# A change to a kernel

A Trainium2 kernel in raw Bass. Each change is traced through the code before it is run; then its result is given, and at the end why.

## The inputs

From the reference program:

~~~python
kernel_name = 'mk_seq_postln_d2_jaxref_r4_8a5948'
~~~

The reference program's inputs, by name, type and shape:

~~~text
L0_attn_x: float32 [4, 1024, 256]
L0_attn_Wq: float32 [256, 256]
L0_attn_Wk: float32 [256, 256]
L0_attn_Wv: float32 [256, 512]
L0_attn_Wg: float32 [256, 512]
L0_attn_Wgk1: float32 [256, 16]
L0_attn_Wgk2: float32 [16, 256]
L0_attn_bgk2: float32 [256]
L0_attn_Wo: float32 [512, 256]
L0_attn_rms_w: float32 [128]
L0_ffn_ln_gamma: float32 [256]
L0_ffn_ln_beta: float32 [256]
L0_ffn_router_w: float32 [8, 256]
L0_ffn_gate_up_w: float32 [8, 1536, 256]
L0_ffn_down_w: float32 [8, 256, 768]
L0_ffn_shared_gate_up_w: float32 [512, 256]
L0_ffn_shared_down_w: float32 [256, 256]
L1_attn_Wq: float32 [512, 256]
L1_attn_bq: float32 [512]
L1_attn_Wk: float32 [512, 256]
L1_attn_bk: float32 [512]
L1_attn_Wv: float32 [256, 256]
L1_attn_bv: float32 [256]
L1_attn_Wo: float32 [256, 256]
L1_attn_bo: float32 [256]
L1_attn_head_norm_w: float32 [16, 16]
L1_attn_lq1: float32 [16, 16]
L1_attn_lk1: float32 [16, 16]
L1_attn_lq2: float32 [16, 16]
L1_attn_lk2: float32 [16, 16]
L1_ffn_Wr: float32 [256, 8]
L1_ffn_Wi: float32 [8, 256, 256]
L1_ffn_Wo: float32 [8, 256, 256]
~~~

## The kernel

This version passes the check below. Parts that the changes do not touch are left out, as marked.

~~~python
from contextlib import ExitStack
import numpy as np
import concourse.bass as bass
from concourse import mybir
F32 = mybir.dt.float32
BF16 = mybir.dt.bfloat16
F32R = mybir.dt.float32r
I32 = mybir.dt.int32
U32 = mybir.dt.uint32
NT = 71
ALU = mybir.AluOpType
ACT = mybir.ActivationFunctionType
AX = mybir.AxisListType.X
class Op:
    def __init__(self, eng, fn, waits, step=1):
        self.eng, self.fn, self.waits, self.step = eng, fn, waits, step
        self.sem, self.value, self.marked = None, 0, False
def flat(x):
    out = []
    for y in x:
        if isinstance(y, (list, tuple)):
            out += flat(y)
        elif y is not None:
            out.append(y)
    return out
class Queues:
    ENGINES = ("pe", "dve", "act", "pool", "sp")
    def __init__(self, nc, ctx, ndma):
        self.q = {e: [] for e in self.ENGINES}
        self.sem = {e: ctx.enter_context(nc.semaphore(f"done_{e}")) for e in self.ENGINES}
        self.dsem = [ctx.enter_context(nc.semaphore(f"dma{i}")) for i in range(ndma)]
        self.dlast = [None] * ndma
        self.n = 0
        self.isem = [ctx.enter_context(nc.semaphore(f"idma{i}")) for i in range(64)]
        self.ilast = [None] * 64
        self.ni = 0
    def add(self, eng, fn, *waits):
        op = Op(eng, fn, flat(waits))
        op.sem = self.sem[eng]
        for w in op.waits:
            w.marked = True
        self.q[eng].append(op)
        return op
    def dma(self, eng, out, in_, *waits):
        k = self.n % len(self.dsem)
        self.n += 1
        waits = flat(waits) + ([self.dlast[k]] if self.dlast[k] else [])
        op = Op(eng, lambda e: e.dma_start(out, in_), waits, 16)
        op.sem, op.marked = self.dsem[k], True
        op.value = 16 + (self.dlast[k].value if self.dlast[k] else 0)
        for w in waits:
            w.marked = True
        self.dlast[k] = op
        self.q[eng].append(op)
        return op
    def idma(self, out, out_off, in_, in_off, *waits):
        k = self.ni % len(self.isem)
        self.ni += 1
        waits = flat(waits) + ([self.ilast[k]] if self.ilast[k] else [])
        op = Op("pool", lambda e: e.indirect_dma_start(out, out_off, in_, in_off), waits, 16)
        op.sem, op.marked = self.isem[k], True
        op.value = 16 + (self.ilast[k].value if self.ilast[k] else 0)
        for w in waits:
            w.marked = True
        self.ilast[k] = op
        self.q["pool"].append(op)
        return op
    def last(self):
        out = [d for d in self.dlast + self.ilast if d]
        for e in self.ENGINES:
            own = [o for o in self.q[e] if o.step == 1]
            if own:
                out.append(own[-1])
        return out
    def barrier(self):
        end = self.last()
        for e in self.ENGINES:
            self.q[e].append(Op(e, None, [o for o in end]))
        for o in end:
            o.marked = True
    def emit(self, nc, ctx):
        for e in self.ENGINES:
            n = 0
            for o in self.q[e]:
                if o.step == 1 and o.fn and o.marked:
                    n += 1
                    o.value = n
        block = ctx.enter_context(nc.Block())
        heads = dict(pe=block.tensor, dve=block.vector, act=block.scalar, pool=block.gpsimd, sp=block.sync)
        for name in self.ENGINES:
            ops = self.q[name]
            def body(e, ops=ops):
                seen = {}
                for o in ops:
                    for w in o.waits:
                        k = id(w.sem)
                        if seen.get(k, 0) < w.value:
                            e.wait_ge(w.sem, w.value)
                            seen[k] = w.value
                    if o.fn:
                        ins = o.fn(e)
                        if o.marked and o.step:
                            ins.then_inc(o.sem, o.step)
            heads[name](body)
def program(nc, A, out, stages=9, dbg=None):
    with ExitStack() as ctx:
        def sb(name, shape, dt=F32, c=ctx):
            return c.enter_context(nc.sbuf_tensor(name, shape, dt))
        Q = Queues(nc, ctx, 40)
        PS = ctx.enter_context(nc.psum_tensor("PS", [128, 8, 512], F32))
        def pe(fn, *w): return Q.add("pe", fn, *w)
        def dve(fn, *w): return Q.add("dve", fn, *w)
        def act(fn, *w): return Q.add("act", fn, *w)
        def pool(fn, *w): return Q.add("pool", fn, *w)
        def mm(o, l, r, start=True, stop=True, w=(), skip=False):
            return pe(lambda e: e.matmul(o, l, r, start=start, stop=stop, skip_group_check=skip), *w)
        def tr(o, i, w=()):
            n = i.shape[0]
            return pe(lambda e: e.transpose(o, i, IDN[0:n, 0:n]), *w)
        def load(name, dst, src, *w, eng="sp"):
            return Q.dma(eng, dst, src, *w)
        def split(hi, lo, src, e1, e2, *w):
            a = e1(lambda e: e.activation(hi, src, ACT.Copy) if e1 is act else e.tensor_copy(hi, src), *w)
            return [a, e2(lambda e: e.tensor_tensor(lo, src, hi.bitcast(F32), ALU.subtract), a, *w)]
        def mm3(o, lh, ll, rh, rl, start, stop, w=()):
            mm(o, lh, rh, start, False, w)
            mm(o, lh, rl, False, False)
            return mm(o, ll, rh, False, stop)
        banks = [(k, []) for k in range(8)]
        def take():
            return banks.pop(0)
        def give(k, *ops):
            banks.append((k, flat(ops)))
        IDN = sb("IDN", [128, 128])
        EPS = sb("EPS", [128, 4])
        ST = sb("ST", [128, 4, 6])
        MV = sb("MV", [128, 4, 2])
        LV = sb("LV", [128, 4])
        RS = sb("RS", [128, 4])
        IREV = sb("IREV", [128, 8])
        GT = [sb(f"GT{i}", [128, 32]) for i in range(2)]
        PI = [sb(f"PI{i}", [128, 32], U32) for i in range(2)]
        XS_D = nc.dram_tensor("xs_sorted", (128 * NT, 256), F32, kind="Internal").ap()
        YS_D = nc.dram_tensor("ys_sorted", (128 * NT, 256), F32, kind="Internal").ap()
        XR_D = nc.dram_tensor("x_resid", (128, 32, 256), F32, kind="Internal").ap()
        l_eps = Q.dma("sp", EPS[:], A["c_eps"])
        l_idn = Q.dma("sp", IDN[:], A["c_idn"])
        l_irev = Q.dma("sp", IREV[:], A["c_irev"])
        def rsqrt(dst, src, tmp, scale, epscol, *w):
            a = act(lambda e: e.activation(tmp, src, ACT.Ln, bias=EPS[:, epscol:epscol + 1], scale=scale), l_eps, *w)
            return act(lambda e: e.activation(dst, tmp, ACT.Exp, scale=-0.5), a)
        ln_state = {"free": []}
        def layernorm(tiles, outs, *w):
            ops = []
            for i, t in enumerate(tiles):
                a = dve(lambda e, i=i, t=t: e.bn_stats(ST[:, i, :], t), *w, ln_state["free"])
                ops.append(a)
            for i in range(len(tiles)):
                a = dve(lambda e, i=i: e.bn_aggr(MV[:, i, :], ST[:, i, :]), ops[i])
            n = len(tiles)
            r = rsqrt(RS[:, 0:n], MV[:, 0:n, 1], LV[:, 0:n], 1.0, 0, a)
            res = []
            for i, (t, o) in enumerate(zip(tiles, outs)):
                res.append(dve(lambda e, i=i, t=t, o=o: e.tensor_scalar(
                    o, t, MV[:, i, 0:1], RS[:, i:i + 1], ALU.subtract, ALU.mult), r))
            ln_state["free"] = [res[-1]]
            return res
        cA = ExitStack()
        NALL = sb("NALL", [128, 32, 256], F32, cA)
        LGA = sb("LGA", [128, 32, 8], F32, cA)
# ... lines 171 to 174 left out
        with ExitStack() as c1:
            s1 = lambda n, s, d=F32: sb(n, s, d, c1)
            WQ, WK = s1("WQ", [128, 2, 256]), s1("WK", [128, 2, 256])
            WV, WG = s1("WV", [128, 2, 512]), s1("WG", [128, 2, 512])
            W1 = s1("W1", [128, 2, 16])
            W2 = s1("W2", [128, 256])
            WO = s1("WO", [128, 4, 256])
            RMS = s1("RMS", [128, 512])
            GAM, BET = s1("GAM", [128, 256]), s1("BET", [128, 256])
            SGU, SDN = s1("SGU", [128, 2, 512]), s1("SDN", [128, 2, 256])
            RW = s1("RW", [128, 2, 8])
            TRI = s1("TRI", [128, 128])
            MSK = s1("MSK", [128, 128], I32)
            XTS = [s1(f"XTS{i}", [128, 2, 4, 128]) for i in range(2)]
            XS = [s1(f"XS{i}", [128, 4, 256]) for i in range(2)]
            NTT = s1("NTT", [128, 2, 4, 128])
            XG = s1("XG", [128, 512])
            GA, GE, GG = s1("GA", [128, 1024]), s1("GE", [128, 1024]), s1("GG", [128, 1024])
            EP, EM = s1("EP", [128, 2, 512]), s1("EM", [128, 2, 512])
            QG = s1("QG", [128, 2, 2, 512])
            KD, KG = s1("KD", [128, 2, 512]), s1("KG", [128, 2, 512])
            KZ = s1("KZ", [128, 2, 4, 256])
            V = s1("V", [128, 4, 512])
            AT = s1("AT", [128, 16, 128])
            SG = s1("SG", [128, 4, 512])
            Y = s1("Y", [128, 4, 512])
            YT = s1("YT", [128, 16, 128])
            S = s1("S", [128, 2, 2, 4, 128])
            SQ = s1("SQ", [128, 128])
            HS = s1("HS", [128, 2, 512])
            SU = s1("SU", [128, 2, 512])
            SS, SL, SR = s1("SS", [128, 16]), s1("SL", [128, 16]), s1("SR", [128, 16])
            lx, lxs = {}, {}
            def load_x(t, *w):
                lx[t] = Q.dma("sp", XTS[t % 2][:].rearrange("p k b s -> p (k b) s"), A["xt"][t], *w)
                lxs[t] = Q.dma("sp", XS[t % 2][:], x_in[:, :, t, :], *w)
            l_w1 = Q.dma("sp", W1[:], A["wgk1"])
# ... lines 212 to 232 left out
                        NALL[:, 0:min(8, NT - 8 * c), :], z_na) for c in range((NT + 7) // 8)]
            f = {k: [] for k in "xg ga ge gg ep em qg kd kg kz v at sg y yt sr ntt hs su".split()}
            s_ready = [z_s] * 8
            s_read = [[] for _ in range(8)]
            xts_read = {}
            G = {}
            def explog():
                act(lambda e: e.preload_act_table_set("natural_log_exp_and_others"))
            def a1(t):
                XTt = XTS[t % 2]
                xt = [XTt[:, k] for k in range(2)]
                bt = lambda k: PS[:, k, :].rearrange("p (b s) -> p b s", b=4)
                g_ = G[t] = {}
                kb, fr = take()
                mm(PS[0:16, kb, :].rearrange("p (b s) -> p b s", b=4), W1[:, 0, :], xt[0], True, False, [fr, lx[t], l_w1])
                a = mm(PS[0:16, kb, :].rearrange("p (b s) -> p b s", b=4), W1[:, 1, :], xt[1], False, True)
                xg = act(lambda e, kb=kb: e.activation(XG[0:16, :], PS[0:16, kb, :], ACT.Copy), a, z_xg, f["xg"])
                give(kb, xg)
                qk = []
                for W, l in ((WQ, l_q), (WK, l_k)):
                    for h in range(2):
                        kb, fr = take()
                        mm(bt(kb), W[:, 0, 128 * h:128 * h + 128], xt[0], True, False, [fr, l])
                        qk.append((kb, mm(bt(kb), W[:, 1, 128 * h:128 * h + 128], xt[1], False, True)))
                g2 = []
                explog()
                for p in range(2):
                    kb, fr = take()
                    for j in range(2):
                        b = 2 * p + j
                        a = mm(PS[:, kb, 256 * j:256 * j + 256], XG[:, 128 * b:128 * b + 128], W2[:],
                               True, True, [fr, xg, l_w2])
                    f["xg"] = [a]
                    c0 = 512 * p
                    z1 = act(lambda e, kb=kb, c0=c0: e.activation(GA[:, c0:c0 + 512], PS[:, kb, :], ACT.Abs), a, f["ga"])
                    z2 = act(lambda e, c0=c0: e.activation(GE[:, c0:c0 + 512], GA[:, c0:c0 + 512], ACT.Exp, scale=-1.0), z1, f["ge"])
                    z3 = act(lambda e, c0=c0: e.activation(GA[:, c0:c0 + 512], GE[:, c0:c0 + 512], ACT.Ln, bias=EPS[:, 2:3]), z2, l_eps)
                    z4 = dve(lambda e, kb=kb, c0=c0: e.scalar_tensor_tensor(
                        out=GG[:, c0:c0 + 512], in0=PS[:, kb, :], scalar=0.0, in1=GA[:, c0:c0 + 512],
                        op0=ALU.min, op1=ALU.subtract), z3, f["gg"])
                    give(kb, z4)
                    g2.append(z4)
                f["ga"], f["ge"] = g2, [z3]
                vr = []
                for b in range(4):
                    kb, fr = take()
                    mm(PS[:, kb, :], xt[0][:, b, :], WV[:, 0, :], True, False, [fr, l_v])
                    a = mm(PS[:, kb, :], xt[1][:, b, :], WV[:, 1, :], False, True)
                    a = act(lambda e, kb=kb, b=b: e.activation(V[:, b, :], PS[:, kb, :], ACT.Copy), a, f["v"])
                    give(kb, a)
                    vr.append(a)
                g_.update(qk=qk, g2=g2, vr=vr)
            def a1g(t):
                XTt = XTS[t % 2]
                sgr = []
                for b in range(4):
                    kb, fr = take()
                    mm(PS[:, kb, :], XTt[:, 0, b, :], WG[:, 0, :], True, False, [fr, l_g])
                    a = mm(PS[:, kb, :], XTt[:, 1, b, :], WG[:, 1, :], False, True)
                    xts_read[t] = [a]
                    a = act(lambda e, kb=kb, b=b: e.activation(SG[:, b, :], PS[:, kb, :], ACT.Silu), a, f["sg"])
                    give(kb, a)
                    a = pool(lambda e, b=b: e.tensor_tensor(SG[:, b, :], SG[:, b, :], RMS[:], ALU.mult), a, l_rms)
                    sgr.append(a)
                G[t]["sgr"] = sgr
            def a2(t):
                g_ = G[t]
                qk, g2 = g_["qk"], g_["g2"]
                qgr, kdr, kgr = [], [], []
                for h in range(2):
                    kb, fr = take()
                    for b in range(4):
                        a = mm(PS[:, kb, 128 * b:128 * b + 128], GG[:, 256 * b + 128 * h:256 * b + 128 * h + 128], TRI[:],
                               True, True, [fr, g2, l_tri])
                    e1 = act(lambda e, kb=kb, h=h: e.activation(EP[:, h, :], PS[:, kb, :], ACT.Exp), a, f["ep"])
                    e2 = act(lambda e, kb=kb, h=h: e.activation(EM[:, h, :], PS[:, kb, :], ACT.Exp, scale=-1.0), a, f["em"])
                    give(kb, e2)
                    f["gg"] = [a]
                    kq, mq = qk[h]
                    for hh in range(2):
                        r = slice(64 * hh, 64 * hh + 64)
                        a = dve(lambda e, r=r, h=h, hh=hh, kq=kq: e.scalar_tensor_tensor(
                            out=QG[r, h, hh, :], in0=PS[r, kq, :], scalar=0.125, in1=EP[r, h, :],
                            op0=ALU.mult, op1=ALU.mult), e1, mq, z_qg, f["qg"])
                    give(kq, a)
                    qgr.append(a)
                    kk, mk = qk[2 + h]
                    a = dve(lambda e, h=h, kk=kk: e.tensor_tensor(KD[:, h, :], PS[:, kk, :], EM[:, h, :], ALU.mult), e2, mk, f["kd"])
                    give(kk, a)
                    kdr.append(a)
                    lastc = EP[:, h, :].rearrange("p (c s) -> p c s", s=64)[:, :, 63:64].to_broadcast([128, 8, 64])
                    a = pool(lambda e, h=h, lastc=lastc: e.tensor_tensor(
                        KG[:, h, :].rearrange("p (c s) -> p c s", s=64), KD[:, h, :].rearrange("p (c s) -> p c s", s=64),
                        lastc, ALU.mult), a, e1, f["kg"])
                    kgr.append(a)
                f["em"] = kdr
                g_.update(qgr=qgr, kdr=kdr, kgr=kgr)
            def a3(t):
                g_ = G[t]
                qgr, kdr, kgr = g_["qgr"], g_["kdr"], g_["kgr"]
                atr = []
                for h in range(2):
                    for p in range(2):
                        kb, fr = take()
                        for j in range(2):
                            b = 2 * p + j
                            a = mm(PS[:, kb, 256 * j:256 * j + 256].rearrange("p (h s) -> p h s", h=2),
                                   KD[:, h, 128 * b:128 * b + 128], QG[:, h, :, 128 * b:128 * b + 128],
                                   True, True, [fr, qgr, kdr])
                        dst = AT[:].rearrange("p (b g) s -> p b g s", b=4)[:, 2 * p:2 * p + 2, 2 * h:2 * h + 2, :]
                        for j in range(2):
                            a2_ = dve(lambda e, kb=kb, j=j, dst=dst: e.copy_predicated(
                                dst[:, j], MSK[:].unsqueeze(1).to_broadcast([128, 2, 128]),
                                PS[:, kb, 256 * j:256 * j + 256].rearrange("p (h s) -> p h s", h=2)),
                                a, z_at, l_msk, f["at"])
                        give(kb, a2_)
                        atr.append(a2_)
                f["kd"] = [a, kgr]
                kzr = []
                for p in range(2):
                    kb, fr = take()
                    for j in range(2):
                        for h in range(2):
                            b = 2 * p + j
                            a = tr(PS[:, kb, 256 * j + 128 * h:256 * j + 128 * h + 128], KG[:, h, 128 * b:128 * b + 128],
                                   [fr, kgr, l_idn])
                    for c in range(2):
                        r = slice(64 * c, 64 * c + 64)
                        a2_ = act(lambda e, r=r, c=c, p=p, kb=kb: e.activation(
                            KZ[r, c, 2 * p:2 * p + 2, :], PS[r, kb, :].rearrange("p (b s) -> p b s", b=2), ACT.Copy), a, z_kz, f["kz"])
                    give(kb, a2_)
                    kzr.append(a2_)
                f["kg"] = [a]
                g_.update(atr=atr, kzr=kzr)
            def a4(t):
                g_ = G[t]
                atr, kzr, kgr, vr, sgr = (g_[k] for k in ("atr", "kzr", "kgr", "vr", "sgr"))
                ob = []
                for b in range(4):
                    kb, fr = take()
                    for hd in range(4):
                        a = mm(PS[:, kb, 128 * hd:128 * hd + 128], AT[:, 4 * b + hd, :], V[:, b, 128 * hd:128 * hd + 128],
                               hd == 0, False, [fr, atr, vr], skip=True)
                    ob.append(kb)
                f["at"] = [a]
                sk = {}
                oend = [None] * 4
                for c in range(2):
                    cur, nxt = c, 1 - c
                    for h in range(2):
                        kb, fr = take()
                        for b in range(4):
                            for hh in range(2):
                                hd = 2 * h + hh
                                a = mm(PS[64 * hh:64 * hh + 64, kb, 128 * b:128 * b + 128],
# ... lines 388 to 411 left out
                for b in range(4):
                    for hd in range(4):
                        i = 4 * b + hd
                        a = act(lambda e, b=b, hd=hd, i=i, kb=ob[b]: e.activation(
                            SQ[:], PS[:, kb, 128 * hd:128 * hd + 128], ACT.Square, accum_out=SS[:, i:i + 1]),
                            oend[b], a if i else f["sr"])
                r = rsqrt(SR[:], SS[:], SL[:], 1.0 / 128, 0, a, f["sr"])
                yr = []
# ... lines 420 to 430 left out
            def b1(t):
                g_ = G[t]
                yr = g_["yr"]
                ytr = []
                for b in range(4):
                    kb, fr = take()
                    for hd in range(4):
                        a = tr(PS[:, kb, 128 * hd:128 * hd + 128], Y[:, b, 128 * hd:128 * hd + 128], [fr, yr[b]])
                    a2_ = act(lambda e, b=b, kb=kb: e.activation(YT[:, 4 * b:4 * b + 4, :], PS[:, kb, :].rearrange("p (h s) -> p h s", h=4), ACT.Copy), a, f["yt"])
                    give(kb, a2_)
                    ytr.append(a2_)
                f["y"] = [a]
                g_["ytr"] = ytr
            def b2(t):
                g_ = G[t]
                ytr = g_["ytr"]
                xs_t = XS[t % 2]
                res = []
                for p in range(2):
                    kb, fr = take()
                    for j in range(2):
                        b = 2 * p + j
                        for hd in range(4):
                            a = mm(PS[:, kb, 256 * j:256 * j + 256], YT[:, 4 * b + hd, :], WO[:, hd, :], hd == 0, hd == 3,
                                   [fr, ytr[b], l_o])
                    a2_ = dve(lambda e, p=p, kb=kb: e.tensor_tensor(
                        xs_t[:, 2 * p:2 * p + 2, :], xs_t[:, 2 * p:2 * p + 2, :],
                        PS[:, kb, :].rearrange("p (b d) -> p b d", b=2), ALU.add), a, lxs[t])
                    give(kb, a2_)
                    res.append(a2_)
                f["yt"] = [a]
                xs = [xs_t[:, b, :] for b in range(4)]
                n1 = layernorm(xs, xs, res)
                n2 = layernorm(xs, [nav[:, b, t, :] for b in range(4)], n1, zx)
                a = pool(lambda e: e.tensor_tensor(nav[:, :, t, :], nav[:, :, t, :], GAM[:].unsqueeze(1).to_broadcast([128, 4, 256]), ALU.mult), n2, l_gam)
                a = pool(lambda e: e.tensor_tensor(nav[:, :, t, :], nav[:, :, t, :], BET[:].unsqueeze(1).to_broadcast([128, 4, 256]), ALU.add), a, l_bet)
                g_.update(n1=n1, nr=a)
            def b3(t):
                g_ = G[t]
                ntr = []
                for k in range(2):
                    kb, fr = take()
                    for b in range(4):
                        a = tr(PS[:, kb, 128 * b:128 * b + 128], nav[:, b, t, 128 * k:128 * k + 128], [fr, g_["nr"]])
                    a = dve(lambda e, k=k, kb=kb: e.tensor_copy(NTT[:, k], PS[:, kb, :].rearrange("p (b s) -> p b s", b=4)), a, f["ntt"])
                    give(kb, a)
                    ntr.append(a)
                g_["ntr"] = ntr
            def b4(t):
                g_ = G[t]
                ntr = g_["ntr"]
                kb, fr = take()
                for b in range(4):
                    mm(PS[:, kb, 8 * b:8 * b + 8], NTT[:, 0, b, :], RW[:, 0, :], True, False, [fr, ntr, l_rw])
                    a = mm(PS[:, kb, 8 * b:8 * b + 8], NTT[:, 1, b, :], RW[:, 1, :], False, True)
                a = dve(lambda e, kb=kb: e.tensor_copy(lgv[:, :, t, :], PS[:, kb, 0:32].rearrange("p (b e) -> p b e", b=4)), a)
                give(kb, a)
                hr = []
                for fx in range(2):
                    ks = []
                    for o in range(2):
                        kb, fr = take()
                        c0 = 256 * o + 128 * fx
                        mm(PS[:, kb, :].rearrange("p (b s) -> p b s", b=4), SGU[:, 0, c0:c0 + 128], NTT[:, 0], True, False, [fr, l_sg])
                        ks.append((kb, mm(PS[:, kb, :].rearrange("p (b s) -> p b s", b=4), SGU[:, 1, c0:c0 + 128], NTT[:, 1], False, True)))
                    (kg, mg), (ku, mu) = ks
                    a1_ = act(lambda e, kg=kg, fx=fx: e.activation(SU[:, fx, :], PS[:, kg, :], ACT.Silu), mg, f["su"])
                    give(kg, a1_)
                    a2_ = dve(lambda e, ku=ku, fx=fx: e.tensor_tensor(HS[:, fx, :], PS[:, ku, :], SU[:, fx, :], ALU.mult), mu, a1_, f["hs"])
                    give(ku, a2_)
                    hr.append(a2_)
                f["ntt"], f["su"] = [mu], [a2_]
                g_["hr"] = hr
            def b5(t):
                g_ = G[t]
                xs_t = XS[t % 2]
                for p in range(2):
                    kb, fr = take()
                    for j in range(2):
                        b = 2 * p + j
                        for fx in range(2):
                            a = mm(PS[:, kb, 256 * j:256 * j + 256], HS[:, fx, 128 * b:128 * b + 128], SDN[:, fx, :], fx == 0, fx == 1,
                                   [fr, g_["hr"], l_sd])
                    a2_ = dve(lambda e, p=p, kb=kb: e.tensor_tensor(
                        xs_t[:, 2 * p:2 * p + 2, :], xs_t[:, 2 * p:2 * p + 2, :],
                        PS[:, kb, :].rearrange("p (b d) -> p b d", b=2), ALU.add), a, g_["n1"], g_["nr"])
                    give(kb, a2_)
                f["hs"] = [a]
                st = Q.dma("sp", x_out[:, :, t, :], xs_t[:], a2_)
                if t + 2 < 8:
                    load_x(t + 2, st, xts_read[t])
            for t in range(9):
                if t < 8:
                    a1(t)
                if t > 0:
                    b1(t - 1)
                if t < 8:
                    a2(t)
                    a1g(t)
                if t > 0:
                    b2(t - 1)
                if t < 8:
                    a3(t)
                if t > 0:
                    b3(t - 1)
                if t < 8:
                    a4(t)
                if t > 0:
                    b4(t - 1)
                    b5(t - 1)
            Q.barrier()
        def finish():
            o = Q.dma("sp", out, X[:], Q.last())
            Q.q["sp"].append(Op("sp", None, [o]))
            if dbg is not None:
                dd = Q.dma("sp", dbg, XT[:], Q.last())
                Q.q["sp"].append(Op("sp", None, [dd]))
            Q.emit(nc, ctx)
        if stages < 2:
            return finish()
        def choose(lg, tag, c, *w):
            b3 = [128, 32, 8]
            LG, PB, OH, T8 = (sb(n + tag, b3, F32, c) for n in ("LG", "PB", "OH", "T8"))
            M1, M2, R1 = (sb(n + tag, [128, 32], F32, c) for n in ("M1", "M2", "R1"))
            up = lambda m: m.unsqueeze(2).to_broadcast(b3)
            a = red(M1[:], lg, ALU.max, *w)
            a = tt(LG[:], lg, up(M1[:]), ALU.subtract, a)
            lg_read = a
            a = act(lambda e: e.activation(PB[:], LG[:], ACT.Exp), a)
            a = red(M2[:], PB[:], ALU.add, a)
            a = dve(lambda e: e.reciprocal(R1[:], M2[:]), a)
            a = tt(PB[:], PB[:], up(R1[:]), ALU.mult, a)
            def top(m, oh, r, a):
                a = red(m[:], PB[:], ALU.max, a)
                a = tt(T8[:], PB[:], up(m[:]), ALU.is_equal, a)
                a = tt(T8[:], T8[:], IREV[:].unsqueeze(1).to_broadcast(b3), ALU.mult, a, l_irev)
                a = red(r[:], T8[:], ALU.max, a)
                return tt(oh[:], T8[:], up(r[:]), ALU.is_equal, a)
            a = top(M1, OH, R1, a)
            a = dve(lambda e: e.scalar_tensor_tensor(out=PB[:], in0=OH[:], scalar=-2.0, in1=PB[:], op0=ALU.mult, op1=ALU.add), a)
            a = top(M2, LG, R1, a)
            return OH, LG, M1, M2, R1, T8, lg_read, a
        tt = lambda o, x, y, op, *w: dve(lambda e: e.tensor_tensor(o, x, y, op), *w)
        red = lambda o, x, op, *w: dve(lambda e: e.tensor_reduce(o, x, AX, op), *w)
        with ExitStack() as c2:
            s2 = lambda n, s, d=F32: sb(n, s, d, c2)
            WALL = s2("WALL", [128, 8 * 4608])
            SLT, ONE = s2("SLT", [128, 128]), s2("ONE", [128, 128])
            CNT = s2("CNT", [128, 104])
            INC = s2("INC", [128, 32, 8])
            TL, IT, BT_ = (s2(n, [128, 8]) for n in ("TL", "IT", "BT_"))
            TE = s2("TE", [128, 72])
            TI = s2("TI", [128, 72], I32)
            PF = s2("PF", [128, 32])
            XI = [s2(f"XI{i}", [128, 256]) for i in range(3)]
            XIT = [s2(f"XIT{i}", [128, 2, 128]) for i in range(2)]
            SI = s2("SI", [128, 768])
            HI = s2("HI", [128, 768])
            HT = s2("HT", [128, 6, 128])
            t8 = lambda m: m.rearrange("p (t e) -> p t e", e=8)
            CC, TOT = t8(SI[:, 0:256]), t8(SI[:, 256:512])
            C32 = SI[:, 512:768].rearrange("p (e t) -> p e t", t=32)
            CT = t8(HI[:, 0:576])
            POS = t8(HT[:].rearrange("p i s -> p (i s)")[:, 0:256])
            YI = [s2(f"YI{i}", [128, 256]) for i in range(2)]
            l_slt, l_cnt = Q.dma("sp", SLT[:], A["c_slt"]), Q.dma("sp", CNT[:], A["c_cnt"])
            l_we = [Q.dma("sp", WALL[:, 4608 * e_:4608 * e_ + 4608], A["we"][e_]) for e_ in range(8)]
            z_one = pool(lambda e: e.memset(ONE[:], 1.0))
            OH1, OH2, M1, M2, R1, T8, _, a = choose(LGA[:], "a", c2)
            g_ = tt(R1[:], M2[:], M1[:], ALU.subtract, a)
            g_ = act(lambda e: e.activation(R1[:], R1[:], ACT.Exp), g_)
            c_ = tt(CC, OH1[:], OH2[:], ALU.add, a)
            kb, fr = take()
            mm(PS[:, kb, 0:256], SLT[:], SI[:, 0:256], True, True, [fr, c_, l_slt])
            a = mm(PS[:, kb, 256:512], ONE[:], SI[:, 0:256], True, True, [z_one])
# ... lines 606 to 631 left out
            te.marked = True
            g_ = dve(lambda e: e.tensor_scalar(GT[1][:], R1[:], 1.0, None, ALU.add), g_)
            g_ = dve(lambda e: e.reciprocal(GT[0][:], GT[1][:]), g_)
            g_ = tt(GT[1][:], R1[:], GT[0][:], ALU.mult, g_)
            sc = []
            for t in range(32):
                for k in range(2):
                    sc.append(Q.idma(XS_D, bass.IndirectOffsetOnAxis(PI[k][:, t:t + 1], 0), NALL[:, t, :], None, pr_))
            xf, xtf, yf = [[], [], []], [[], []], [[], []]
            set_free = [[[], [], []], [[], [], []]]
# ... lines 642 to 644 left out
            def load_rows(s):
                lx2[s] = Q.dma("sp", XI[s % 3][:], XS_D[128 * s:128 * s + 128, :], sc, xf[s % 3])
            def turn_rows(s):
                bk = 6 + s % 2
                for k in range(2):
                    a = tr(PS[:, bk, 128 * k:128 * k + 128], XI[s % 3][:, 128 * k:128 * k + 128], [b67[s % 2], lx2[s]])
                xf[s % 3] = [a]
                a = dve(lambda e: e.tensor_copy(XIT[s % 2][:], PS[:, bk, 0:256].rearrange("p (k s) -> p k s", k=2)), a, xtf[s % 2])
                b67[s % 2] = [a]
                xtr2[s] = a
            regs = {}
            def wide(s, off, n):
                return lambda: WALL[:, bass.ds(regs["r"][s % 2] + off, n)]
            def mmr(o, l, get, start, stop, w=()):
                return pe(lambda e: e.matmul(o, l, get(), start=start, stop=stop), *w)
            def expert_of(s):
                def go(e):
                    regs.setdefault("r", {})[s % 2] = e.value_load(TI[0:1, s:s + 1], min_val=0, max_val=7 * 4608)
                    return None
                Q.q["pe"].append(Op("pe", go, [te]))
                Q.q["pe"][-1].step = 0
            def up_piece(s, c):
                bk = 3 * (s % 2) + c
                mmr(PS[:, bk, :], XIT[s % 2][:, 0, :], wide(s, 512 * c, 512), True, False, [set_free[s % 2][c], xtr2[s], l_we])
                return mmr(PS[:, bk, :], XIT[s % 2][:, 1, :], wide(s, 1536 + 512 * c, 512), False, True)
            def hidden(s, a):
                gu = PS[:, 3 * (s % 2):3 * (s % 2) + 3, :].rearrange("p k s -> p (k s)")
                a1_ = act(lambda e: e.activation(SI[:], gu[:, 0:768], ACT.Silu), a, sif)
                a2_ = dve(lambda e: e.tensor_tensor(HI[:], gu[:, 768:1536], SI[:], ALU.mult), a1_, a, hif)
                sif[:] = [a2_]
                for c in range(3):
                    set_free[s % 2][c] = [a2_]
                hr2[s] = a2_
            def turn_hidden(s):
                b0 = 3 * (s % 2)
                for i in range(6):
                    a = tr(PS[:, b0 + i // 4, 128 * (i % 4):128 * (i % 4) + 128], HI[:, 128 * i:128 * i + 128], [set_free[s % 2], hr2[s]])
                hif[:] = [a]
                a = act(lambda e: e.activation(HT[:].rearrange("p i s -> p (i s)"), PS[:, b0:b0 + 2, :].rearrange("p k s -> p (k s)")[:, 0:768], ACT.Copy), a, htf)
                set_free[s % 2][0] = set_free[s % 2][1] = [a]
                ht2[s] = a
            def down(s):
                bk = 3 * (s % 2) + 2
                for i in range(6):
                    a = mmr(PS[:, bk, 0:256], HT[:, i, :], wide(s, 3072 + 256 * i, 256), i == 0, i == 5, [set_free[s % 2][2], ht2[s]])
                htf[:] = [a]
                y = YI[s % 2]
                a = dve(lambda e: e.tensor_copy(y[:], PS[:, bk, 0:256]), a, yf[s % 2])
                set_free[s % 2][2] = [a]
                yf[s % 2] = [Q.dma("sp", YS_D[128 * s:128 * s + 128, :], y[:], a)]
# ... lines 695 to 718 left out
        PARTS = nc.dram_tensor("parts", (2, 3, 512, 4096), BF16, kind="Internal").ap()
        X = sb("X", [128, 32, 256])
        VP_D = nc.dram_tensor("values", (4, 128, 8, 288), F32, kind="Internal").ap()
        with ExitStack() as c3:
            s3 = lambda n, s, d=F32: sb(n, s, d, c3)
            XH, XO = s3("XH", [128, 2, 4096], F32R), s3("XO", [128, 2, 4096], F32R)
            XL = [s3(f"XL{i}", [128, 4, 256]) for i in range(2)]
            YG = [s3(f"YG{i}", [128, 256]) for i in range(6)]
# ... lines 727 to 730 left out
            def combine(gI, i):
# ... lines 732 to 734 left out
                if i < 4:
                    t = 4 * gI + i
                    a = []
                    for k in range(2):
                        z = (2 * t + k) % len(YG)
                        g = gathered.pop(0)
                        src = xl[:, i, :] if k == 0 else X[:, t, :]
                        a = dve(lambda e, t=t, k=k, z=z, src=src: e.scalar_tensor_tensor(
                            out=X[:, t, :], in0=YG[z][:], scalar=GT[k][:, t:t + 1], in1=src, op0=ALU.mult, op1=ALU.add),
# ... lines 744 to 750 left out
                def turn_x():
                    xr_ = []
                    for k in range(2):
                        kb, fr = take()
                        for i in range(4):
                            a = tr(PS[:, kb, 128 * i:128 * i + 128], xs[i][:, 128 * k:128 * k + 128], [fr, n1])
                        c_ = slice(512 * gI, 512 * gI + 512)
                        h = split(XH[:, k, c_], XO[:, k, c_], PS[:, kb, :], act, dve, a)
                        give(kb, h)
                        xr_ += h
                    xtr[gI] = xr_
                return turn_x
            def gather(t):
                for k in range(2):
                    z = (2 * t + k) % len(YG)
                    gathered.append(Q.idma(YG[z][:], None, YS_D, bass.IndirectOffsetOnAxis(PI[k][:, t:t + 1], 0), ygf[z]))
            gathered, lxl, last_x = [], {}, [None]
            WW = [s3(f"WW{i}", [128, 2, 1024]) for i in range(2)]
            WWH = [s3(f"WWH{i}", [128, 2, 1024], F32R) for i in range(2)]
            WWL = [s3(f"WWL{i}", [128, 2, 1024], F32R) for i in range(2)]
            WV1, BV = s3("WV1", [128, 2, 256]), s3("BV", [128, 256])
            WVH, WVL = s3("WVH", [128, 2, 256], F32R), s3("WVL", [128, 2, 256], F32R)
            VS = s3("VS", [128, 4, 288])
            BB = s3("BB", [128, 2, 2, 4])
            CS = s3("CS", [128, 2, 1024])
            NP = 4
            T1 = [s3(f"TA{i}", [128, 512]) for i in range(NP)]
            T2 = [s3(f"TB{i}", [128, 512]) for i in range(NP)]
            PP = [s3(f"PP{i}", [128, 3, 512], BF16) for i in range(NP)]
            for t in range(3):
                gather(t)
            l_ww = [Q.dma("sp", WW[i][:], A["wqk"][i]) for i in range(2)]
            l_v1, l_bv = Q.dma("sp", WV1[:], A["wv1"]), Q.dma("sp", BV[:], A["bv"])
            l_bb, l_cs = Q.dma("sp", BB[:], A["bqk"]), Q.dma("sp", CS[:], A["c_cs"])
            r_ww = [split(WWH[i][:], WWL[i][:], WW[i][:], act, dve, l_ww[i]) for i in range(2)]
            r_wv = split(WVH[:], WVL[:], WV1[:], act, dve, l_v1)
            z_vs = dve(lambda e: e.memset(VS[:], 1.0))
            tf, pf, vsf = [[] for _ in range(NP)], [[] for _ in range(NP)], [z_vs]
# ... lines 789 to 809 left out
                def first():
                    h = act(lambda e: e.activation(pp[:, 0, :], t1[:], ACT.Copy), r, pf[i % NP])
                    return dve(lambda e: e.tensor_tensor(t1[:], t1[:], pp[:, 0, :], ALU.subtract), h)
                def second(d):
                    m = act(lambda e: e.activation(pp[:, 1, :], t1[:], ACT.Copy), d)
                    l = pool(lambda e: e.tensor_tensor(pp[:, 2, :], t1[:], pp[:, 1, :], ALU.subtract), m)
                    tf[i % NP] = [l]
                    w = Q.dma("sp", PARTS[qi, :, 128 * fb:128 * fb + 128, tok:tok + 512].rearrange("c p s -> p c s"), pp[:], l)
                    pf[i % NP] = [w]
# ... lines 819 to 838 left out
            def feeder():
                for gI in range(8):
                    for i in range(4):
                        t = 4 * gI + i
                        if t + 3 < 32:
                            yield lambda t=t, gI=gI, i=i: (combine(gI, i), gather(t + 3))
                        else:
                            yield lambda gI=gI, i=i: combine(gI, i)
                    box = []
                    yield lambda gI=gI, box=box: box.append(combine(gI, 4))
                    yield lambda box=box: box[0]()
# ... lines 850 to 853 left out
            for b in range(4):
                for qi in range(2):
                    for fb in range(4):
                        for hf in range(2):
                            ends.append([rotate(i, b, qi, fb, hf), None])
                            if i > 0:
                                ends[i - 1][1] = ends[i - 1][0][0]()
# ... lines 861 to 871 left out
        with ExitStack() as c4:
            s4 = lambda n, s, d=F32: sb(n, s, d, c4)
            QS = [s4(f"QS{i}", [128, 4, 1024], BF16) for i in range(4)]
            KS = [s4(f"KS{i}", [128, 4, 1024], BF16) for i in range(4)]
            VP = [s4(f"VP{i}", [128, 8, 288]) for i in range(2)]
            NE_ = 3
            NACC = 1
            E = s4("E", [128, NE_, 4, 512])
            IDB = s4("IDB", [128, 128], BF16)
            MR = s4("MR", [128, 128], BF16)
            WO1 = s4("WO1", [128, 2, 256])
            BO, HN = s4("BO", [128, 256]), s4("HN", [128, 256])
            L1, L2, NL = s4("L1", [128, 16]), s4("L2", [128, 16]), s4("NL", [128, 16])
            NM = [s4(f"NM{i}", [128, 4, 8]) for i in range(2)]
            MP = [s4(f"MP{i}", [32, 3, 128], BF16) for i in range(2)]
            MT = s4("MT", [32, 128])
            OT = s4("OT", [128, 1024])
            OA = [s4("OA", [128, 8, 256])] * 2
            OB = s4("OB", [128, 8, 256])
            RC = s4("RC", [128, 8, 4])
            O1, O2 = s4("O1", [128, 8, 2, 16]), s4("O2", [128, 8, 2, 16])
            MS, ML = s4("MS", [128, 128]), s4("ML", [128, 128])
            LQ = OB[:].rearrange("p i d -> p (i d)").rearrange("p (a d) -> p a d", d=256)
            l_m = Q.dma("sp", E[:, 0, 0, 0:128], A["c_mrc"])
            l_idb = act(lambda e: e.activation(IDB[:], IDN[:], ACT.Copy))
            l_mr = act(lambda e: e.activation(MR[:], E[:, 0, 0, 0:128], ACT.Copy), l_m)
            l_o1 = Q.dma("sp", WO1[:], A["wo1"])
            l_bo, l_hn = (Q.dma("sp", d[:], A[n]) for d, n in ((BO, "bo"), (HN, "hn")))
            l_lq = Q.dma("sp", LQ[:, 0:4, :], A["lam"])
            z_k = [dve(lambda e, i=i: e.memset(KS[i][96:128], 1.0)) for i in range(4)]
# ... lines 902 to 909 left out
            nl = dve(lambda e: e.scalar_tensor_tensor(out=NL[:], in0=L2[:], scalar=-li, in1=L1[:], op0=ALU.add, op1=ALU.subtract), a)
            hn = dve(lambda e: e.tensor_scalar(HN[:], HN[:], 1.0 - li, None, ALU.mult), l_hn)
            kvread = {}
            fl, ml, vr = {}, {}, {}
            turn = {"n": 0, "free": [[], []]}
            SB = [4, 5, 6] if NACC == 1 else [4, 5]
# ... lines 916 to 918 left out
            def pair():
                k = turn["n"] % 2
                turn["n"] += 1
                return k, turn["free"][k]
            def pv(k):
                return PS[:, 2 * k:2 * k + 2, :]
            def fetch(v):
                b, g = v // 8, v % 8
                ops = []
                for qi, D in ((0, QS[v % 4]), (1, KS[v % 4])):
                    for r0, n, kp in ((0, 3, 0), (48, 2, 1), (80, 1, 2)):
                        for c in range(n):
                            src = PARTS[qi, c if qi == 0 else kp, 64 * g:64 * g + 64, 1024 * b:1024 * b + 1024]
                            ops.append(Q.dma("sp", D[r0 + 16 * c:r0 + 16 * c + 16, :, :],
                                             src.rearrange("(j r) s -> r j s", r=16), kvread.get(v - 4), z_k))
                fl[v] = ops
            nmfree, mpfree, otfree, rcfree = [[], []], [[], []], [[], []], []
            efree = [[] for _ in range(NE_)]
            cnt = {"e": 0, "pend": None}
            vread, oread = {}, [[], []]
            mtfree = []
            def load_values(b):
                vr[b] = [Q.dma("sp", VP[b % 2][:], VP_D[b], vread.get(b - 2))]
            def maxima(v):
                Qs, Ks, nm = QS[v % 4], KS[v % 4], NM[v % 2]
                jobs = [(i, (2 * p, 2 * p + 1)) for i in range(4) for p in range(2)]
                jobs += [(i, (j,)) for i in range(4, 8) for j in range(4)]
                def step(i, js):
                    k, fr = pair()
                    W = 128 * (i + 1)
                    for n_, j in enumerate(js):
                        lhs = Qs[0:96, j, 128 * i:128 * i + 128]
                        for p in range((W + 511) // 512):
                            n = min(512, W - 512 * p)
                            bank = 2 * k + (n_ if len(js) == 2 else p)
                            a = mm(PS[:, bank, 0:n], lhs, Ks[0:96, j, 512 * p:512 * p + n], True, True, [fr, fl[v]])
                            if 512 * p + n == W:
                                a = mm(PS[:, bank, n - 128:n], IDB[:], MR[:], False, True, [l_idb, l_mr], skip=True)
                    if len(js) == 2:
                        src, dst = pv(k)[:, :, 0:W], nm[:, js[0]:js[0] + 2, i]
                    else:
                        src, dst = pv(k).rearrange("p k s -> p (k s)")[:, 0:W], nm[:, js[0], i:i + 1]
                    a = dve(lambda e: e.tensor_reduce(dst, src, AX, ALU.max), a, nmfree[v % 2])
                    turn["free"][k] = [a]
                    cnt["nm"] = a
                return [lambda i=i, js=js: step(i, js) for i, js in jobs]
            def subtract_rows(v, a):
                k, fr = pair()
# ... lines 967 to 979 left out
            def exponentials(v):
# ... lines 981 to 983 left out
                for p in range(2):
                    for kt in range(4 * p + 4):
# ... lines 986 to 988 left out
                        for pr in range(2):
                            def step(p=p, kt=kt, q0=q0, n=n, pr=pr, st=st):
                                if pr == 0:
                                    st["e"] = cnt["e"] % NE_
# ... lines 993 to 1060 left out
            def norm(b):
                oa = OA[b % 2]
                oh = oa[:].rearrange("p i (h d) -> p (i h) d", d=16)
                a = pool(lambda e: e.tensor_tensor(OB[:], oa[:], oa[:], ALU.mult), oar[b], obfree)
                a = dve(lambda e: e.tensor_reduce(MS[:], OB[:].rearrange("p i (h d) -> p (i h) d", d=16), AX, ALU.add), a)
                ob_read = a
                bo = pool(lambda e: e.tensor_tensor(X[:, 8 * b:8 * b + 8, :], X[:, 8 * b:8 * b + 8, :],
                          BO[:].unsqueeze(1).to_broadcast([128, 8, 256]), ALU.add), l_bo)
                a = rsqrt(MS[:], MS[:], ML[:], 1.0 / 16, 1, a)
                a = pool(lambda e: e.tensor_tensor(oh, oh, MS[:].unsqueeze(2).to_broadcast([128, 128, 16]), ALU.mult), a)
                a = pool(lambda e: e.tensor_tensor(oa[:], oa[:], HN[:].unsqueeze(1).to_broadcast([128, 8, 256]), ALU.mult), a, hn)
                later.append([9, lambda: project(b, a, bo, ob_read)])
            def project(b, a, bo, ob_read):
                oa = OA[b % 2]
                OTT = OB[:].rearrange("p i d -> p (i d)").rearrange("p (k s) -> p k s", k=2)
# ... lines 1076 to 1100 left out
            def due():
                now = [x for x in later if x[0] <= 0]
                later[:] = [x for x in later if x[0] > 0]
                for x in later:
                    x[0] -= 1
                for x in now:
                    x[1]()
# ... lines 1108 to 1133 left out
        with ExitStack() as c5:
            s5 = lambda n, s, d=F32: sb(n, s, d, c5)
            RW2 = s5("RW2", [128, 2, 8])
            COMB = s5("COMB", [128, 32, 8])
            WI = s5("WI", [128, 8, 2, 256])
            WO2 = s5("WO2", [128, 8, 2, 256])
            CH, CL = s5("CH", [128, 2, 8, 256], F32R), s5("CL", [128, 2, 8, 256], F32R)
            XF = [s5(f"XF{i}", [128, 2, 512]) for i in range(2)]
            ZH, ZL = s5("ZH", [128, 2, 4096], F32R), s5("ZL", [128, 2, 4096], F32R)
            YO = [s5(f"YO{i}", [128, 4, 256]) for i in range(2)]
# ... lines 1144 to 1163 left out
            def logits(n, ev):
                for i in range(4):
                    t = 4 * n + i
                    mm(pl[:, t, :], XF[n % 2][:, 0, 128 * i:128 * i + 128], RW2[:, 0, :], True, False, [frl, l_rw, ev])
                    a = mm(pl[:, t, :], XF[n % 2][:, 1, 128 * i:128 * i + 128], RW2[:, 1, :], False, True)
                xff[n % 2].append(a)
                return a
            def join(e_):
                kb, fr = take()
                for m in range(2):
                    for k in range(2):
                        a = mm(PS[:, kb, 256 * m:256 * m + 256], WI[:, e_, k, 128 * m:128 * m + 128], WO2[:, e_, k, :],
                               k == 0, k == 1, [fr, l_w[e_]])
                c_ = split(CH[:, :, e_, :], CL[:, :, e_, :], PS[:, kb, :].rearrange("p (m o) -> p m o", m=2), act, dve, a)
                give(kb, c_)
                cr.append(c_)
# ... lines 1180 to 1213 left out
def layout(inputs):
# ... lines 1215 to 1225 left out
    a["rms"] = bc(np.tile(f("L0_attn_rms_w"), 4))
# ... lines 1227 to 1233 left out
    a["c_eps"] = np.tile(np.array([1e-5, 1e-6, 1.0, 0.0], np.float32), (128, 1))
    a["c_irev"] = np.tile(np.arange(8, 0, -1).astype(np.float32), (128, 1))
# ... lines 1236 to 1240 left out
    a["c_cnt"] = np.tile(np.concatenate([128.0 * np.arange(32), np.arange(72)]).astype(np.float32), (128, 1))
# ... lines 1242 to 1264 left out
def kernel(**inputs):
    import concourse.bacc as bacc
    from concourse.bass_utils import run_bass_kernel_spmd
    a = layout(inputs)
    nc = bacc.Bacc("TRN2", target_bir_lowering=False, num_devices=1)
    aps = {k: nc.dram_tensor("in_" + k, v.shape, mybir.dt.from_np(v.dtype), kind="ExternalInput").ap() for k, v in a.items()}
    out = nc.dram_tensor("out_0_dram", (128, 32, 256), F32, kind="ExternalOutput").ap()
    program(nc, aps, out)
    r = run_bass_kernel_spmd(nc, [{"in_" + k: v for k, v in a.items()}], core_ids=[0])
    got = r.results[0]["out_0_dram"]
    return np.ascontiguousarray(got.transpose(1, 0, 2).reshape(4, 1024, 256))
~~~

## The check

Each version is built for the chip and then run in the instruction-level simulator with its race detector on. The run must end, and the outputs must be finite and agree with the reference within bounds. A version can fail by a data race, a semaphore race, a deadlock, NaN or inf, wrong values, a read of memory that it has not written, or a refusal by the build. The simulator fills memory that was never written with NaN and refuses most reads of bytes that still belong to an earlier tile. The race detector takes semaphore waits and drains, with what follows from them, as order. Queue order serves between TensorE's matmuls and transposes, except in the row-tile case below; on another engine it does not order a compute instruction's write after an earlier compute instruction's read, whatever the distance. It also counts as data races, when nothing orders them, two engines on one PSUM bank and 32-partition quadrant, reads included; two matmuls from different row tiles of one tiling mode into one bank and quadrant; and two Pool instructions in which different Q7 cores both read or both write the same 16 partitions, the cores being counted from each operand's start partition. A wait on an engine's compute instruction covers its earlier compute instructions. Most reads of SBUF or PSUM bytes last written under another tensor's name are refused, padding included.

## Change 1, to the kernel above

~~~diff
--- before.py
+++ after.py
@@ -149,6 +149,8 @@
         def rsqrt(dst, src, tmp, scale, epscol, *w):
             a = act(lambda e: e.activation(tmp, src, ACT.Ln, bias=EPS[:, epscol:epscol + 1], scale=scale), l_eps, *w)
             return act(lambda e: e.activation(dst, tmp, ACT.Exp, scale=-0.5), a)
+        def explog():
+            act(lambda e: e.preload_act_table_set("natural_log_exp_and_others"))
         ln_state = {"free": []}
         def layernorm(tiles, outs, *w):
             ops = []
@@ -236,8 +238,6 @@
             s_read = [[] for _ in range(8)]
             xts_read = {}
             G = {}
-            def explog():
-                act(lambda e: e.preload_act_table_set("natural_log_exp_and_others"))
             def a1(t):
                 XTt = XTS[t % 2]
                 xt = [XTt[:, k] for k in range(2)]
@@ -273,6 +273,9 @@
                     give(kb, z4)
                     g2.append(z4)
                 f["ga"], f["ge"] = g2, [z3]
+                g_.update(qk=qk, g2=g2)
+            def a1v(t):
+                xt = [XTS[t % 2][:, k] for k in range(2)]
                 vr = []
                 for b in range(4):
                     kb, fr = take()
@@ -281,7 +284,7 @@
                     a = act(lambda e, kb=kb, b=b: e.activation(V[:, b, :], PS[:, kb, :], ACT.Copy), a, f["v"])
                     give(kb, a)
                     vr.append(a)
-                g_.update(qk=qk, g2=g2, vr=vr)
+                G[t]["vr"] = vr
             def a1g(t):
                 XTt = XTS[t % 2]
                 sgr = []
@@ -294,6 +297,7 @@
                     give(kb, a)
                     a = pool(lambda e, b=b: e.tensor_tensor(SG[:, b, :], SG[:, b, :], RMS[:], ALU.mult), a, l_rms)
                     sgr.append(a)
+                explog()
                 G[t]["sgr"] = sgr
             def a2(t):
                 g_ = G[t]
@@ -364,7 +368,7 @@
                     kzr.append(a2_)
                 f["kg"] = [a]
                 g_.update(atr=atr, kzr=kzr)
-            def a4(t):
+            def a4(t, between):
                 g_ = G[t]
                 atr, kzr, kgr, vr, sgr = (g_[k] for k in ("atr", "kzr", "kgr", "vr", "sgr"))
                 ob = []
@@ -378,6 +382,8 @@
                 sk = {}
                 oend = [None] * 4
                 for c in range(2):
+                    if c == 1:
+                        between()
                     cur, nxt = c, 1 - c
                     for h in range(2):
                         kb, fr = take()
@@ -499,6 +505,7 @@
                     a2_ = dve(lambda e, ku=ku, fx=fx: e.tensor_tensor(HS[:, fx, :], PS[:, ku, :], SU[:, fx, :], ALU.mult), mu, a1_, f["hs"])
                     give(ku, a2_)
                     hr.append(a2_)
+                explog()
                 f["ntt"], f["su"] = [mu], [a2_]
                 g_["hr"] = hr
             def b5(t):
@@ -520,23 +527,26 @@
                 if t + 2 < 8:
                     load_x(t + 2, st, xts_read[t])
             for t in range(9):
-                if t < 8:
+                now, before = t < 8, t > 0
+                if now:
                     a1(t)
-                if t > 0:
+                if before:
                     b1(t - 1)
-                if t < 8:
+                if now:
                     a2(t)
+                    a1v(t)
+                if before:
+                    b2(t - 1)
+                if now:
+                    a3(t)
                     a1g(t)
-                if t > 0:
-                    b2(t - 1)
-                if t < 8:
-                    a3(t)
-                if t > 0:
+                if before:
                     b3(t - 1)
-                if t < 8:
-                    a4(t)
-                if t > 0:
+                if now:
+                    a4(t, lambda: b4(t - 1) if t > 0 else None)
+                else:
                     b4(t - 1)
+                if before:
                     b5(t - 1)
             Q.barrier()
         def finish():
@@ -596,6 +606,7 @@
             l_slt, l_cnt = Q.dma("sp", SLT[:], A["c_slt"]), Q.dma("sp", CNT[:], A["c_cnt"])
             l_we = [Q.dma("sp", WALL[:, 4608 * e_:4608 * e_ + 4608], A["we"][e_]) for e_ in range(8)]
             z_one = pool(lambda e: e.memset(ONE[:], 1.0))
+            explog()
             OH1, OH2, M1, M2, R1, T8, _, a = choose(LGA[:], "a", c2)
             g_ = tt(R1[:], M2[:], M1[:], ALU.subtract, a)
             g_ = act(lambda e: e.activation(R1[:], R1[:], ACT.Exp), g_)
@@ -779,6 +790,7 @@
             PP = [s3(f"PP{i}", [128, 3, 512], BF16) for i in range(NP)]
             for t in range(3):
                 gather(t)
+            explog()
             l_ww = [Q.dma("sp", WW[i][:], A["wqk"][i]) for i in range(2)]
             l_v1, l_bv = Q.dma("sp", WV1[:], A["wv1"]), Q.dma("sp", BV[:], A["bv"])
             l_bb, l_cs = Q.dma("sp", BB[:], A["bqk"]), Q.dma("sp", CS[:], A["c_cs"])
@@ -892,6 +904,7 @@
             O1, O2 = s4("O1", [128, 8, 2, 16]), s4("O2", [128, 8, 2, 16])
             MS, ML = s4("MS", [128, 128]), s4("ML", [128, 128])
             LQ = OB[:].rearrange("p i d -> p (i d)").rearrange("p (a d) -> p a d", d=256)
+            explog()
             l_m = Q.dma("sp", E[:, 0, 0, 0:128], A["c_mrc"])
             l_idb = act(lambda e: e.activation(IDB[:], IDN[:], ACT.Copy))
             l_mr = act(lambda e: e.activation(MR[:], E[:, 0, 0, 0:128], ACT.Copy), l_m)
~~~

### Trace

1. The hunks, in order.
- `explog` moves to the scope of `program`. It queues one ACT instruction with no waits and no data operand.
- The V projection leaves `a1` and becomes `a1v`. It touches `XTS[t%2]`, `WV`, four banks, `V`, `f["v"]` and `G[t]["vr"]`.
- `explog()` is added at the end of `a1g`.
- `a4` takes `between` and calls it at the top of trip `c == 1`.
- `explog()` is added at the end of `b4`.
- The loop order becomes a1, b1, a2, a1v, b2, a3, a1g, b3, a4 (with b4 inside), b5. This touches the `banks` list, every `f[...]` token and the queue order on PE, ACT, DVE and Pool.
- `explog()` is added in the c2, c3 and c4 phases.

2. Can an `explog` op carry a semaphore increment?
`Q.add` gives it `step = 1`. It is marked only if waited on, and its result is dropped, so only `last()` can mark it, through `own[-1]` on ACT.
- Phase 1: the last ACT op in program order used to be the second Silu of `b4(7)`. At `t = 8` the order is now `b1(7)`, `b2(7)`, `b3(7)`, `b4(7)`, `b5(7)`.
- `b4(7)` ends with `explog()`, and `b5` has only `mm`, `dve` and `Q.dma`.
- So at `Q.barrier()` the ACT entry of `end` is the `explog` op, and `o.marked = True` is set on it.
- In `emit`, it gets `o.value = n`, then `ins = o.fn(e)` and `ins.then_inc(o.sem, o.step)` run.
- In the passing code the only `explog` sat inside `a1`, followed by `z1`, so it was never marked. This is a new use of the return value of `preload_act_table_set`.
- If the call returns an instruction, the increment is attached. If it returns None, the build stops. The Trainium skill does not say what this builder returns. Its page "ScalarE: Activation LUTs" calls `ACT_TABLE_LOAD` a real ACT-engine instruction, which favours a returned instruction.

3. If the increment attaches, is the barrier still complete?
All engines wait for `done_act` at the `explog` value. The check states that a wait on an engine's compute instruction covers its earlier compute instructions. Independently, the last Silu `a1_` is waited on by DVE `a2_`, and the last DVE op, in `b5(7)`, is also in `end`. ACT's earlier work is therefore covered twice.

4. Does `take()` ever meet an empty list, or return a bank still held? There are eight banks.
- `a1` takes 1 and gives it, holds 4 `qk` banks, then takes and gives 2 one at a time. The peak is 5.
- `b1` peaks at 5. `a2` returns all four `qk` banks.
- `a1v`, `b2`, `a3`, `a1g` and `b3` each take and give one at a time, with none held.
- `a4` holds the four `ob` banks. In trip `c = 0` it takes one bank per `h`.
- The `give` of those two lies in lines 388 to 411, which are left out.
- If they are given inside the trip, `b4` starts with 4 free. If they are still held, it starts with 2 free.
- `b4` takes 1 and gives it, then holds `kg` and `ku` and gives both, twice. It needs 2, so both cases fit.
- If the banks were held across both trips, `c = 1` would find 2 free after `b4`, the same as before the change.
- Each `fr` travels with its bank, so a changed rotation keeps the release waits.

5. Can `b4`'s matmuls disturb the open accumulation in `ob`?
`ob[b]` is opened with `start` at `hd == 0` and continued later. `b4` writes only banks popped from the free list. The Trainium skill page "PSUM — Partial Sum Buffer" says that `first_mm` clears the bits of the bank containing the output and only that bank. The `ob` bits stay intact. In `b4`'s logits bank, `b = 0..3` each open and close a group before the next start, so finished data is kept.

6. Does a moved wait point forward and close a cycle?
Every wait names an Op created earlier in Python order, and each queue is in creation order. The earliest unfinished op always has its waits met, so no cycle can form. The keys read exist in time:
- `vr` is set in `a1v(t)` and `sgr` in `a1g(t)`, both before `a4(t)`.
- `ntr` is set in `b3(t-1)` before `between()`, and `hr` before `b5(t-1)`.
- The lambda is called within the same trip, so `t` is current. At `t = 0` it does nothing. At `t = 4` it runs `b4(3)`. At `t = 8` the `else` branch runs `b4(7)`.

7. `V` writes in `a1v(t)`.
They wait on `a` and on `f["v"]`, which was last set in `a4(t-1)`. No `a4` lies between the old and new positions, so the token is the same. The `xt` reads lack `lx[t]`, as before. PE waited on `lx[t]` in `a1(t)`'s first matmul, earlier in the same queue, and that wait blocks what follows. `l_v` is kept.

8. Reload of `XTS[t%2]`.
`load_x(t+2, st, xts_read[t])` is issued in `b5(t)`. `xts_read[t]` is the last matmul of `a1g(t)`. `a1v(t)` precedes `a1g(t)` on PE, so the wait still covers the last reader. For `t = 0`, `b5(0)` runs in trip 1, after `a1g(0)`. For `t = 5` it loads tile 7 into slot 1, and `a1g(6)` reads slot 0.

9. `SG` writes in `a1g(t)`, now later.
They wait on `f["sg"]` from `a4(t-1)`, unchanged. On Pool the order in a trip changes from KG, SG×4, GAM, BET to KG, GAM, BET, SG×4. These are full 128-partition operands starting at partition 0, so each core keeps its own 16 partitions. The broadcasts lie along the free axis. `SG` ops wait on their Silu and the `nav` ops on `n2`.

10. `b4(t-1)` inside `a4(t)`.
- Its buffers are `NTT`, `lgv`, `SU` and `HS`, none of which appear in the printed `a4`.
- `NTT` reads wait on `ntr`. The next `b3` waits on `f["ntt"] = [mu]`.
- `SU` waits on `f["su"]`. `HS` waits on `f["hs"]` from `b5(t-2)`, still the latest.
- `b4` has its own locals, so `a` in `a4` is untouched.
- The closures bind `kb`, `kg` and `ku` by default argument.

11. Table sets and later phases.
Silu follows an `exp` set load in the passing code too, inside `a1g`. The skill page on activation LUTs warns that a function missing from the active set gives wrong values silently, and says a compiler pass normally places a load before each activation that needs one. The loads added in `a1g` and `b4` follow the Silus there. In c2 `explog` is followed by the Exp in `choose`, in c3 by `split`'s `act`, and in c4 by `l_idb`, so none of these is last at a barrier. No SBUF is added.

12. Weighing.
No race, cycle or bank shortage follows from the printed lines. The riskiest new data access is `b4`'s PSUM use while `ob` is open, closed by `kb, fr = take()` with at least 2 free banks. The open point is step 2: `then_inc` on the result of `preload_act_table_set` at the barrier, which would be a build refusal if nothing usable is returned. The printed lines do not settle that, and a real ACT instruction is the likelier return. A pass is forecast, with a build refusal second.

Verdict before the run: it passes the check (chance of passing: 62 in 100).

### Result

The version failed with a semaphore race.

~~~text
SemaphoreRace: Activation (I-27736) increments semaphore 102:done_act from 392 to 393 and is not ordered after DVE (I-22163)'s wait for it >= 391, which can be met by Activation (I-27733) (incremented it to 391) and also by this update: on hardware the wait may pass after either.
~~~

## Trying a fix

The message says that `done_act` goes from 392 to 393 without order after a DVE wait for 391. Each tile's ACT work gives likely 49 marked ops (some of the waits that mark them lie in left-out lines), so eight tiles end at 392. The Silus of `b4(7)` are then 391 and 392, and the DVE wait is that of the first `HS` product. Step 2 saw that the `explog()` added after them becomes `own[-1]`, so `Q.barrier()` marks it; it makes the update to 393. It has no waits, and the check evidently does not order a table preload's increment behind the activations before it. A repair can keep every preload out of the semaphore count and let the last Silu represent ACT. Setting `step` to 0 inside `explog` does so at all its calls and keeps each preload's place.

~~~diff
--- before.py
+++ after.py
@@ -151,5 +151,6 @@
             return act(lambda e: e.activation(dst, tmp, ACT.Exp, scale=-0.5), a)
         def explog():
-            act(lambda e: e.preload_act_table_set("natural_log_exp_and_others"))
+            op = act(lambda e: e.preload_act_table_set("natural_log_exp_and_others"))
+            op.step = 0
         ln_state = {"free": []}
         def layernorm(tiles, outs, *w):
~~~

For each engine `last()` takes only ops with `step == 1`, so the barrier takes the second Silu of `b4(7)`, whose value stays 392. `emit` neither numbers nor increments a zero-step op, yet still calls its `fn`, as with `expert_of`. Nobody waits on a preload, and it writes no tensor, so no data order is lost. Bank use and tokens are untouched. The remaining risk is a race from the reordered pieces or from left-out lines that this message hid. Chance of passing: 89 in 100.

The patched version passed the check.

The run confirms that the barrier completes without the preload's increment, and that no race, wrong value or build refusal lay behind it in the check; the patched version was not run on a chip. The patch cures the reported fault by removing the increment that the message names. It gives up only the barrier's wait for the preload itself, which writes no tensor. The 49 marked ops per tile rest partly on left-out lines. All calls share the mended helper, so no other place needs it.

## Why change 1 failed

The rule that decides the case: for a wait for at least a count, an increment that it did not count is safe when it is ordered after the wait or after the increments that the wait counted; ordered after neither, it can, as here, meet the wait in place of a counted one. By the message, the preload's update is ordered after neither. Before the change, `z1` followed the only `explog()` in the same `a1`, so `last()` never picked a preload and none was marked.

Harm on a chip is unsettled. The Trainium skill's "PSUM — Partial Sum Buffer" says that a sequencer-only increment can fire early but engine-attached ones fire on completion.

The trace in hindsight. Step 2 found the exact place: the preload becomes the marked last ACT op at `Q.barrier()`. It asked only whether the call returns an instruction.

Step 3 asked "If the increment attaches, is the barrier still complete?" It relied on "a wait on an engine's compute instruction covers its earlier compute instructions", and did not ask whether a table preload increments in completion order like an activation. Its second cover, through the DVE ops, concerns the barrier alone. The earlier waits on the shared `done_act` were never tested against an early increment.

The printed code held the hint: `expert_of` sets `Q.q["pe"][-1].step = 0` on an op that must not count, and `last()` skips such ops.

Step 12's "No race, cycle or bank shortage follows from the printed lines" carried the gap of step 3 on. Its second forecast, a build refusal from an unusable return value, did not occur, since the message shows the increment attached. The patched version never calls `then_inc` on a preload.

To carry over. When a change makes another op increment an engine's shared counting semaphore, as when a table preload becomes the last op before a barrier that marks it, test every wait on that semaphore that does not count the new increment. The increment is safe when it is ordered after the wait, or after the increments that the wait counted; ordered after neither, it can meet the wait in place of a counted one.
